# Two mixture-of-experts layers around a Mamba selective-scan layer

A Trainium2 kernel in raw Bass, and a series of changes to it. Each change is traced through the code, then its result is given.

The kernel runs three phases over 8 rows of 512 tokens, each phase a `Block` with one instruction stream per engine, and keeps the residual in `x_sb`. In a mixture-of-experts phase TensorE forms `product` for 18 experts per row from weights and activations that are split into high and low float32r parts, ScalarE applies Silu, VectorE multiplies, Pool makes the low part of the activation, and `down` runs `LAG = 3` experts behind. `Setup` loads and splits the weights in five chunks while the first row starts. The Mamba phase works through 16 states in 8 pairs with `tensor_tensor_scan` on VectorE, while ScalarE and Pool prepare the softplus of the next row. Order between engines comes from semaphores that count up over all rows, several of which start with a credit.

## The inputs

The reference program's inputs, by name, type and shape:

~~~text
L0_attn_hidden_states: float32 [8, 512, 128]
L0_attn_W_in: float32 [128, 256]
L0_attn_W_xproj: float32 [128, 40]
L0_attn_W_dt: float32 [8, 128]
L0_attn_b_dt: float32 [128]
L0_attn_A_log: float32 [128, 16]
L0_attn_D: float32 [128]
L0_attn_W_out: float32 [256, 128]
L0_attn_K_x: float32 [128, 1, 4]
L0_attn_b_x: float32 [128]
L0_attn_K_z: float32 [128, 1, 4]
L0_attn_b_z: float32 [128]
L0_ffn_router_w: float32 [16, 128]
L0_ffn_bias: float32 [16]
L0_ffn_gate_w: float32 [16, 128, 128]
L0_ffn_up_w: float32 [16, 128, 128]
L0_ffn_down_w: float32 [16, 128, 128]
L0_ffn_sh_gate_w: float32 [128, 256]
L0_ffn_sh_up_w: float32 [128, 256]
L0_ffn_sh_down_w: float32 [256, 128]
~~~

## The kernel

This version passes the check below. Parts that the changes do not touch are left out, as marked.

~~~python
import numpy as np
import concourse.bass as bass
from concourse import mybir
from contextlib import ExitStack
FP32 = mybir.dt.float32
F32R = mybir.dt.float32r
BF16 = mybir.dt.bfloat16
ALU = mybir.AluOpType
ACT = mybir.ActivationFunctionType
AX = mybir.AxisListType
P = 128
D = 128
BATCH, SEQ = 8, 512
TT = SEQ // P
E, NSH = 16, 2
NE = E + NSH
GROUPS, TOP_EXPERTS, TOP_GROUPS = 4, 4, 2
EPG = E // GROUPS
ROUTE_SCALE = 2.5
NS, RANK, TAPS = 16, 8, 4
EPS = 1e-5
LAG = 3
PARTS = 3
PAIRS = NS // 2
# ... lines 25 to 27 left out
LN_STEPS = 2 * TT + 1
def run(pieces):
    for _ in pieces:
        pass
class Steps:
    def __init__(self, eng, sem, base):
        self.eng, self.sem, self.base, self.n = eng, sem, base, 0
    def do(self, ins):
        ins.then_inc(self.sem, 1)
        self.n += 1
    def settle(self):
        self.eng.wait_ge(self.sem, self.base + self.n)
    def settle_apart(self):
        self.settle()
        self.eng.sem_inc(self.sem, 1)
        self.n += 1
def program(nc, x_in, w_in, w_xproj, w_dt, b_dt, a_log, d_skip, w_out, k_x, b_x, k_z, b_z,
            router_w, route_bias, gate_w, up_w, down_w, sh_gate_w, sh_up_w, sh_down_w, out):
    ctx = ExitStack()
    with ctx:
        def sb(name, shape, dt=FP32):
            return ctx.enter_context(nc.sbuf_tensor(name, shape, dt))
        def sem(name):
            return ctx.enter_context(nc.semaphore(name))
# ... lines 52 to 63 left out
        bank = [ctx.enter_context(nc.psum_tensor(f"bank{n}", [P, 2, SEQ], FP32)) for n in range(4)]
# ... lines 65 to 116 left out
        z = [sb(f"z{n}", [P, SEQ]) for n in range(2)]
        delta = [sb(f"delta{n}", [P, SEQ]) for n in range(2)]
        du = [sb(f"du{n}", [P, SEQ]) for n in range(2)]
        bc_parts = [sb(f"bc_parts{n}", [P, SEQ], BF16) for n in range(2)]
        y_sb = sb("y_sb", [P, SEQ])
        setup = Setup(nc, ctx, dict(locals()))
        moe_phase(nc, ctx, "f1", dict(locals()), setup, None)
        mamba_phase(nc, ctx, dict(locals()), setup)
        moe_phase(nc, ctx, "f2", dict(locals()), None, out)
class Setup:
    CHUNKS = [(0, NSH), (NE - LAG, NE), (NSH, 6), (6, 10), (10, NE - LAG)]
    DVE_CHUNKS = 3
    SELECTS = 2 * (1 + PARTS)
    def __init__(self, nc, ctx, m):
        self.nc, self.m = nc, m
        def sem(name):
            return ctx.enter_context(nc.semaphore(name))
        self.x_first, self.x_rest = sem("x_first"), sem("x_rest")
        self.router_loaded, self.small_loaded = sem("router_loaded"), sem("small_loaded")
        self.experts_loaded = [sem(f"experts_loaded{n}") for n in range(len(self.CHUNKS))]
        self.idents, self.halves, self.selects = sem("idents"), sem("halves"), sem("selects")
        self.zeroed, self.consts = sem("zeroed"), sem("consts")
        self.selectors_done, self.edges, self.lo_pool = sem("selectors_done"), sem("edges"), sem("lo_pool")
        self.hi_done, self.lo_done, self.taps_done = sem("hi_done"), sem("lo_done"), sem("taps_done")
        self.xp_pe, self.xp_act, self.a_step = sem("xp_pe"), sem("xp_act"), sem("a_step")
    def load(self, sp):
        m = self.m
        x_sb, stage, x_in = m["x_sb"], m["stage"], m["x_in"]
        sp.dma_start(x_sb[:, 1], x_in[0].rearrange("(t p) d -> p t d", p=P)).then_inc(self.x_first, 16)
        sp.dma_start(m["router_sb"][:, :], m["router_w"]).then_inc(self.router_loaded, 16)
        sp.dma_start(m["bias_sb"][:, :, :],
                     m["route_bias"].partition_broadcast(P).unsqueeze(1).broadcast_to([P, TT, E])
                     ).then_inc(self.router_loaded, 16)
        for (a, b), done in zip(self.CHUNKS, self.experts_loaded):
            if a == 0:
                srcs = (m["sh_gate_w"].rearrange("d (q f) -> d q f", q=NSH),
                        m["sh_up_w"].rearrange("d (q f) -> d q f", q=NSH),
                        m["sh_down_w"].rearrange("(q f) d -> f q d", q=NSH))
            else:
                srcs = [m[n][a - NSH:b - NSH].rearrange("e r c -> r e c") for n in ("gate_w", "up_w", "down_w")]
            for n, src in enumerate(srcs):
                sp.dma_start(stage[:, a:b, n, :], src).then_inc(done, 16)
        sp.dma_start(x_sb[:, 2:BATCH + 1], x_in[1:BATCH].rearrange("b (t p) d -> p b t d", p=P)
                     ).then_inc(self.x_rest, 16)
        small = [(m["w_in_sb"][:, :, :], m["w_in"].rearrange("d (h c) -> d h c", h=2)),
                 (m["taps_row"][:, 0].rearrange("p c k -> p (c k)"), m["k_x"].partition_broadcast(P)),
                 (m["taps_row"][:, 1].rearrange("p c k -> p (c k)"), m["k_z"].partition_broadcast(P)),
                 (m["w_xp"][:, :], m["w_xproj"]), (m["w_dt_sb"][:, :], m["w_dt"]),
                 (m["w_out_sb"][:, :, :], m["w_out"].rearrange("(h c) d -> c h d", h=2)),
                 (m["b_x_sb"][:, :], m["b_x"]), (m["b_z_sb"][:, :], m["b_z"]), (m["b_dt_sb"][:, :], m["b_dt"]),
                 (m["d_sb"][:, :], m["d_skip"]), (m["a_log_sb"][:, :], m["a_log"])]
        for dst, src in small:
            sp.dma_start(dst, src).then_inc(self.small_loaded, 16)
        self.small = 16 * len(small)
    def wait_small(self, eng):
        eng.wait_ge(self.small_loaded, self.small)
    def pool_first(self, pool):
        nc, m = self.nc, self.m
        for v in (m["ident"], m["ident_bf"]):
            nc.gpsimd.memset(v[:], 0.0).then_inc(self.idents, 1)
        nc.gpsimd.memset(m["before"][:], 1.0).then_inc(self.idents, 1)
        nc.gpsimd.memset(m["minus_half"][:], -0.5).then_inc(self.halves, 1)
        pool.wait_ge(self.idents, 3)
        for v in (m["ident"], m["ident_bf"]):
            nc.gpsimd.affine_select(out=v[:], in_=v[:], compare_op=ALU.not_equal, fill=1.0, base=0,
                                    pattern=[[-1, P]], channel_multiplier=1).then_inc(self.idents, 1)
        nc.gpsimd.affine_select(out=m["before"][:], in_=m["before"][:], compare_op=ALU.is_gt, fill=0.0, base=0,
                                pattern=[[1, GROUPS], [-1, GROUPS]], channel_multiplier=0).then_inc(self.idents, 1)
        pool.wait_ge(self.halves, 1)
    def pool_zeros(self, pool):
        nc, m = self.nc, self.m
        for v in (m["act_hi"][:].bitcast(FP32), m["act_lo"][:].bitcast(FP32)):
            nc.gpsimd.memset(v, 0.0).then_inc(self.zeroed, 1)
    def pool_second(self, pool):
        nc, m = self.nc, self.m
        steps = Steps(pool, self.selects, 0)
        for v in (m["sel_e_row"], m["sel_n_row"]):
            steps.do(nc.gpsimd.memset(v[:], 0.0))
        for part in range(PARTS):
            steps.settle()
            for v, rows in ((m["sel_e_row"], E), (m["sel_n_row"], 2 * NS)):
                steps.do(nc.gpsimd.affine_select(out=v[:], in_=v[:], compare_op=ALU.not_equal, fill=1.0,
                                                 base=-part * rows, pattern=[[-1, rows]], channel_multiplier=1))
        steps.settle()
        assert steps.n == self.SELECTS
        for v in (m["x_pad"][:, 0:1], m["x_pad"][:, SEQ + 1:SEQ + TAPS - 1], m["bc_parts"][0][:],
                  m["bc_parts"][1][:], m["u"][1][:], m["z"][1][:], m["y_sb"][:]):
            nc.gpsimd.memset(v, 0.0).then_inc(self.edges, 1)
        for n in range(self.DVE_CHUNKS, len(self.CHUNKS)):
            self.low_part(nc.gpsimd, pool, n, self.lo_pool)
        self.wait_small(pool)
        for h in range(2):
            for k in range(TAPS):
                nc.gpsimd.tensor_tensor(m["w_tap"][:, h, k, :], m["w_in_sb"][:, h, :], m["taps_row"][:, h, :, k],
                                        ALU.mult).then_inc(self.taps_done, 1)
    def act_high_parts(self, ae, chunks):
        for n in chunks:
            a, b = self.CHUNKS[n]
            ae.wait_ge(self.experts_loaded[n], 48)
            self.nc.scalar.activation(self.m["w_hi"][:, a:b], self.m["stage"][:, a:b], ACT.Copy
                                      ).then_inc(self.hi_done, 1)
    def act_selector(self, ae, name, rows):
        m = self.m
        ae.wait_ge(self.selects, self.SELECTS)
        self.nc.scalar.activation(m[name][:], m[f"{name}_row"][:].unsqueeze(2).broadcast_to([P, rows, P]),
                                  ACT.Copy).then_inc(self.selectors_done, 1)
    def low_part(self, engine, queue, n, done):
        a, b = self.CHUNKS[n]
        flat = lambda v: v[:, a:b].rearrange("p e n c -> p (e n c)")
        queue.wait_ge(self.hi_done, n + 1)
        engine.tensor_tensor(flat(self.m["w_lo"]), flat(self.m["stage"]),
                             flat(self.m["w_hi"]).bitcast(FP32), ALU.subtract).then_inc(done, 1)
    def dve_low_parts(self, dve, chunks):
        for n in chunks:
            self.low_part(self.nc.vector, dve, n, self.lo_done)
    def pe_wait_parts(self, pe, k):
        for n, (a, _) in enumerate(self.CHUNKS):
            if n == 1:
                a = 0
            if k == a and n < self.DVE_CHUNKS:
                pe.wait_ge(self.lo_done, n + 1)
            elif k == a:
                pe.wait_ge(self.lo_pool, n + 1 - self.DVE_CHUNKS)
    def dve_zeros(self, dve):
        nc, m = self.nc, self.m
        zero = Steps(dve, self.consts, 0)
        for v in (m["x_sb"][:, 0], m["x_sb"][:, BATCH + 1:], m["c_parts"][:]):
            zero.do(nc.vector.memset(v, 0.0))
        zero.do(nc.vector.memset(m["same_tile"][:], 1.0))
        for n, (a, b) in enumerate(LOG1P):
            if n == len(LOG1P) - 1:
                b *= LOG1P_SCALE
            zero.do(nc.vector.memset(m["log_consts"][:, 2 * n:2 * n + 1], a))
            zero.do(nc.vector.memset(m["log_consts"][:, 2 * n + 1:2 * n + 2], b))
        zero.settle()
        zero.do(nc.vector.memset(m["same_tile"][:, :, 0:1], 0.0))
        zero.settle()
    def pe_delta_weight(self, pe, bank):
        nc, m = self.nc, self.m
        self.wait_small(pe)
        nc.tensor.transpose(bank[0:RANK, 0, 0:P], m["w_xp"][:, 0:RANK], m["ident"][:, :]).then_inc(self.xp_pe, 1)
        pe.wait_ge(self.xp_act, 1)
        nc.tensor.matmul(bank[:, 1, 0:P], m["w_xp_t"][:, :], m["w_dt_sb"][:, :], start=True,
                         stop=True).then_inc(self.xp_pe, 1)
    def act_delta_weight(self, ae, bank):
        nc, m = self.nc, self.m
        ae.wait_ge(self.xp_pe, 1)
        nc.scalar.activation(m["w_xp_t"][:, :], bank[0:RANK, 0, 0:P], ACT.Copy).then_inc(self.xp_act, 1)
        ae.wait_ge(self.xp_pe, 2)
        nc.scalar.activation(m["w_delta"][:, :], bank[:, 1, 0:P], ACT.Copy).then_inc(self.xp_act, 1)
    def act_decay_rates(self, ae):
        nc, m = self.nc, self.m
        nc.scalar.activation(m["a_neg"][:, :], m["a_log_sb"][:, :], ACT.Exp).then_inc(self.a_step, 1)
        ae.wait_ge(self.a_step, 1)
        nc.scalar.mul(m["a_neg"][:, :], m["a_neg"][:, :], -1.0).then_inc(self.a_step, 1)
        ae.wait_ge(self.a_step, 2)
def norm_stats(nc, steps, x_sb, slot, stats, mean_var, var_eps, ready):
    for t in range(TT):
        steps.do(nc.vector.bn_stats(stats[:, t, :], x_sb[:, slot, t, :]))
    yield
    steps.settle_apart()
    for t in range(TT):
        steps.do(nc.vector.bn_aggr(mean_var[:, t, :], stats[:, t, :]))
    steps.settle()
    nc.vector.tensor_scalar(var_eps[:, :], mean_var[:, :, 1], EPS, None, ALU.add).then_inc(ready, 1)
    yield
def norm_apply(nc, x_sb, slot, xn, mean_var, rstd, done):
    for t in range(TT):
        nc.vector.tensor_scalar(xn[:, t, :], x_sb[:, slot, t, :], mean_var[:, t, 0:1], rstd[:, t:t + 1],
                                ALU.subtract, ALU.mult).then_inc(done, 1)
def moe_phase(nc, ctx, tag, m, setup, out):
    (x_sb, ident, ident_bf, w_hi, w_lo, xn, stats, mean_var, var_eps, rstd, minus_half, bank, router_sb,
# ... lines 289 to 298 left out
    def sem(name):
        return ctx.enter_context(nc.semaphore(f"{tag}_{name}"))
# ... lines 301 to 314 left out
    ROUTE_STEPS = 34
    with (nc.sbuf_tensor(f"{tag}_x_hi", [P, 2, SEQ], F32R) as x_hi,
          nc.sbuf_tensor(f"{tag}_x_lo", [P, 2, SEQ], F32R) as x_lo, nc.Block() as block):
        @block.sync
        def _(sp):
            if setup:
                setup.load(sp)
            if out is not None:
                rows = out.rearrange("b (t p) d -> b p t d", p=P)
                with sp.Fori(0, BATCH) as i:
                    sp.wait_ge(x_added, i + 2)
                    sp.dma_start(rows[i], x_sb[:, i + 1]).then_inc(stored, 16)
                sp.wait_ge(stored, 16 * BATCH)
        @block.gpsimd
        def _(pool):
            def norm_root(r):
                pool.wait_ge(var_ready, r + 1)
                nc.gpsimd.tensor_tensor(rstd[:, :], var_eps[:, :], minus_half[:, :], ALU.pow).then_inc(rstd_ready, 1)
            if setup:
                setup.pool_first(pool)
                setup.pool_zeros(pool)
            norm_root(0)
            if setup:
                setup.pool_second(pool)
            with pool.Fori(0, BATCH // 2) as turn:
                for q in range(2):
                    i = turn * 2 + q
                    for k in range(NE):
                        if k == 3:
                            norm_root(i + 1)
                        g = i * NE + k
                        pool.wait_ge(hi_ready, g + 1)
                        nc.gpsimd.tensor_tensor(act_lo[:, k % 3], act[:, k % 2], act_hi[:, k % 3].bitcast(FP32),
                                                ALU.subtract).then_inc(lo_ready, 1)
        @block.scalar
        def _(ae):
            nc.scalar.preload_act_table_set("silu_and_others")
            def copy_xt(r):
                ae.wait_ge(xt_ready, r + 1)
                nc.scalar.activation(xt[:, :], misc, ACT.Copy).then_inc(xt_copied, 1)
            def tanh(r):
                ae.wait_ge(logits_ready, r + 1)
                nc.scalar.activation(th[:].rearrange("p t e -> p (t e)"), misc[:, 0:TT * E], ACT.Tanh,
                                     scale=0.5).then_inc(tanh_ready, 1)
            def read_acc(i):
                nc.scalar.activation(out_t[:, :], acc, ACT.Copy, scale=0.5).then_inc(acc_read, 1)
            copy_xt(0)
            if setup:
                setup.act_high_parts(ae, [0])
            tanh(0)
            if setup:
                setup.act_high_parts(ae, [1])
                setup.act_selector(ae, "sel_e", E)
                setup.act_high_parts(ae, [2, 3, 4])
                setup.act_selector(ae, "sel_n", 2 * NS)
            with ae.Fori(0, BATCH // 2) as turn:
                for q in range(2):
                    i = turn * 2 + q
                    for k in range(NE):
                        g = i * NE + k
                        if k == 1:
                            ae.wait_ge(ct_ready, i + 1)
                            nc.scalar.activation(c_t[:, :], misc_bf[:, 0:SEQ], ACT.Copy).then_inc(ct_copied, 1)
                        ae.wait_ge(h_ready, g + 1)
                        ae.wait_ge(act_ready, g + 1)
                        nc.scalar.activation(sg[:, k % 2], h_bank[:, k % 2], ACT.Silu).then_inc(sg_ready, 1)
                        for j in ([k - 1] if k else []) + ([k] if k == NE - 1 else []):
                            ae.wait_ge(act_ready, i * NE + j + 3)
                            ae.wait_ge(down_done, i * NE + j + LAG - 1)
                            nc.scalar.activation(act_hi[:, j % 3], act[:, j % 2], ACT.Copy).then_inc(hi_ready, 1)
                        if k == LAG - 1:
                            ae.wait_ge(down_done, i * NE + LAG + 1)
                            read_acc(i)
                        if k == 6:
                            ae.wait_ge(x_split, 2 * i + 2)
                            copy_xt(i + 1)
                        if k == 8:
                            tanh(i + 1)
            if setup:
                setup.act_delta_weight(ae, c_bank)
            ae.wait_ge(down_done, BATCH * NE + LAG + 1)
            ae.wait_ge(ot_ready, BATCH)
            read_acc(BATCH)
        @block.vector
        def _(dve):
# ... lines 400 to 404 left out
            def stats_of(r, slot):
                steps = Steps(dve, norm_step, r * LN_STEPS)
                return norm_stats(nc, steps, x_sb, slot, stats, mean_var, var_eps, var_ready)
            def apply_to(r, slot):
                dve.wait_ge(rstd_ready, r + 1)
                norm_apply(nc, x_sb, slot, xn, mean_var, rstd, xn_ready)
            def route(r, first=False):
# ... lines 412 to 497 left out
                nc.vector.tensor_tensor(c_parts[:, :, 2 * E:3 * E], rest[:], c_parts[:, :, E:2 * E],
                                        ALU.subtract).then_inc(parts_ready, 1)
                assert s.n == ROUTE_STEPS, s.n
                yield
            def split_x(r, q):
                dve.wait_ge(xt_copied, r + 1)
                nc.vector.tensor_copy(x_hi[:, q], xt[:, :]).then_inc(x_split, 1)
                yield
                dve.wait_ge(x_split, 2 * r + 1)
                nc.vector.tensor_tensor(x_lo[:, q], xt[:, :], x_hi[:, q].bitcast(FP32),
                                        ALU.subtract).then_inc(x_split, 1)
                yield
            def add_rows(i):
                dve.wait_ge(ot_ready, i + 1)
                nc.vector.tensor_tensor(x_sb[:, i], x_sb[:, i], misc.rearrange("p (t d) -> p t d", t=TT),
                                        ALU.add).then_inc(x_added, 1)
            if setup:
                dve.wait_ge(setup.x_first, 16)
            run(stats_of(0, 1))
            apply_to(0, 1)
            if setup:
                setup.dve_zeros(dve)
                dve.wait_ge(setup.router_loaded, 32)
                dve.wait_ge(setup.idents, 6)
            run(split_x(0, 0))
            if setup:
                setup.dve_low_parts(dve, [0])
            run(route(0, first=True))
            if setup:
                setup.dve_low_parts(dve, range(1, setup.DVE_CHUNKS))
                dve.wait_ge(setup.x_rest, 16)
            with dve.Fori(0, BATCH // 2) as turn:
                for q in range(2):
                    i = turn * 2 + q
                    norming, routing, splitting = stats_of(i + 1, i + 2), route(i + 1), split_x(i + 1, 1 - q)
                    for k in range(NE):
                        g = i * NE + k
                        dve.wait_ge(sg_ready, g + 3)
                        if k >= NSH:
                            r = i * E + (k - NSH)
                            dve.wait_ge(cb_ready, r + 1)
                            nc.vector.tensor_tensor(sg[:, k % 2], sg[:, k % 2], c_bank[:, k % 2],
                                                    ALU.mult).then_inc(w_done, 1)
                        dve.wait_ge(u_ready, g + 1)
                        if k >= NSH:
                            dve.wait_ge(w_done, r + 3)
                        dve.wait_ge(lo_ready, g + LAG - 1)
                        nc.vector.tensor_tensor(act[:, k % 2], sg[:, k % 2], u_bank[:, k % 2],
                                                ALU.mult).then_inc(act_ready, 1)
                        if k in (1, 2):
                            next(norming)
# ... lines 549 to 562 left out
        def _(pe):
            def transpose_xn(r):
                pe.wait_ge(xn_ready, TT * (r + 1))
                for t in range(TT):
                    last = nc.tensor.transpose(misc[:, t * P:(t + 1) * P], xn[:, t, :], ident[:, :])
                last.then_inc(xt_ready, 1)
            def logits(r):
                pe.wait_ge(xt_copied, r + 1)
                for t in range(TT):
                    last = nc.tensor.matmul(misc[:, t * E:(t + 1) * E], xt[:, t * P:(t + 1) * P],
                                            router_sb[:, :], start=True, stop=True)
                last.then_inc(logits_ready, 1)
            def transpose_parts(r):
                pe.wait_ge(tanh_ready, r + 1)
                pe.wait_ge(parts_ready, r + 1)
                for t in range(TT):
                    last = nc.tensor.transpose(misc_bf[:, t * P:(t + 1) * P], c_parts[:, t, :], ident_bf[:, :])
                last.then_inc(ct_ready, 1)
            def down(i, k):
                j = k % NE
                pe.wait_ge(lo_ready, i * NE + k + 1 + LAG)
                if k == 0:
                    pe.wait_ge(acc_read, i + 1)
# ... lines 586 to 591 left out
            def transpose_out(i):
                pe.wait_ge(acc_read, i + 1)
                for t in range(TT):
                    last = nc.tensor.transpose(misc[:, t * P:(t + 1) * P], out_t[:, t * P:(t + 1) * P], ident[:, :])
                last.then_inc(ot_ready, 1)
            def product(dst, n, k, q, new_row=None):
                if new_row is not None:
                    pe.wait_ge(x_split, 2 * new_row + 1)
                nc.tensor.matmul(dst, w_hi[:, k, n, :], x_hi[:, q], start=True, stop=False)
                nc.tensor.matmul(dst, w_lo[:, k, n, :], x_hi[:, q], start=False, stop=False)
                if new_row is not None:
                    pe.wait_ge(x_split, 2 * new_row + 2)
                return nc.tensor.matmul(dst, w_hi[:, k, n, :], x_lo[:, q], start=False, stop=True)
            if setup:
                pe.wait_ge(setup.idents, 6)
            transpose_xn(0)
            if setup:
                pe.wait_ge(setup.router_loaded, 32)
            logits(0)
            if setup:
                pe.wait_ge(setup.zeroed, 2)
                pe.wait_ge(setup.hi_done, 1)
                pe.wait_ge(setup.selectors_done, 1)
            nc.tensor.matmul(acc, w_hi[:, 0, 2, :], act_hi[:, 1], start=True, stop=True)
            with pe.Fori(0, BATCH // 2) as turn:
                for q in range(2):
                    i = turn * 2 + q
                    for k in range(NE):
                        g = i * NE + k
                        if setup:
                            setup.pe_wait_parts(pe, k)
                        pe.wait_ge(sg_ready, g + 1)
                        product(h_bank[:, k % 2], 0, k, q, i if k == 0 else None).then_inc(h_ready, 1)
                        if k < LAG:
                            down(i, k - LAG)
                        pe.wait_ge(act_ready, g + 1)
# ... lines 628 to 652 left out
def mamba_phase(nc, ctx, m, setup):
# ... lines 654 to 663 left out
    def place(*shape):
        n = int(np.prod(shape))
        at[0] += n
        v = room[:, at[0] - n:at[0]]
        return v.rearrange("p (a s l) -> p a s l", a=shape[0], s=shape[1]) if len(shape) == 3 else (
            v.rearrange("p (s l) -> p s l", s=shape[0]) if len(shape) == 2 else v)
# ... lines 670 to 677 left out
    def sem(name):
        return ctx.enter_context(nc.semaphore(f"mb_{name}"))
# ... lines 680 to 683 left out
    first_part, rest_ready, second_part, parts_ready = (
        sem("first_part"), sem("rest_ready"), sem("second_part"), sem("parts_ready"))
    soft_act, soft_pool, du_ready = sem("soft_act"), sem("soft_pool"), sem("du_ready")
    b_ready, c_ready, decay_ready = sem("b_ready"), sem("c_ready"), sem("decay_ready")
    in_done = sem("in_done")
    scan_done = sem("scan_done")
    mul_done = sem("mul_done")
    sum_done = sem("sum_done")
    out_ready = sem("out_ready")
    x_added = sem("x_added")
    y_ready, zeroed = sem("y_ready"), sem("zeroed")
    pair_added = sem("pair_added")
    ACT_SOFT, POOL_SOFT = 11, 5
    SOFT_PIECES = (0, 0, 0, 1, 2, 2, 1, 0)
    with nc.sbuf_tensor("states", [P, 2, 2, SEQ], FP32) as states, nc.Block() as block:
        @block.gpsimd
        def _(pool):
            def norm_root(r):
                pool.wait_ge(var_ready, r + 1)
                nc.gpsimd.tensor_tensor(rstd[:, :], var_eps[:, :], minus_half[:, :], ALU.pow).then_inc(rstd_ready, 1)
            def soft(r, q):
                count = Steps(pool, soft_pool, r * POOL_SOFT)
                pool.wait_ge(soft_act, (r + 1) * ACT_SOFT)
                product = soft_e
                for factor in soft_factors:
                    count.settle()
                    count.do(nc.gpsimd.tensor_tensor(soft_e, product, factor, ALU.mult))
                    yield
                count.settle()
                count.do(nc.gpsimd.tensor_tensor(delta[q][:, :], soft_e, soft_relu, ALU.add))
                assert count.n == POOL_SOFT
                yield
                count.settle()
                nc.gpsimd.tensor_tensor(du[q][:, :], delta[q][:, :], u[q][:, :], ALU.mult).then_inc(du_ready, 1)
                yield
            norm_root(0)
            norm_root(1)
            run(soft(0, 0))
            with pool.Fori(0, BATCH // 2) as turn:
                for q in range(2):
                    i = turn * 2 + q
                    softening = soft(i + 1, 1 - q)
                    for n in range(PAIRS):
                        pool.wait_ge(mul_done, i * PAIRS + n + 3)
                        both = state_c[:, n % 2]
                        nc.gpsimd.tensor_tensor(both[:, 0], both[:, 0], both[:, 1], ALU.add).then_inc(pair_added, 1)
                        if n == 3:
                            norm_root(i + 2)
                        for _ in range(SOFT_PIECES[n]):
                            next(softening)
        @block.scalar
        def _(ae):
            def copy_xt(r):
                ae.wait_ge(xt_ready, r + 1)
                nc.scalar.activation(x_pad[:, 1:SEQ + 1], misc, ACT.Copy).then_inc(xt_copied, 1)
            def gelu(r, h, dst, bias):
                ae.wait_ge(conv_ready, 2 * r + 1 + h)
                nc.scalar.activation(dst[:, :], front[:, h, :], ACT.Gelu, bias=bias[:, 0:1]).then_inc(gated, 1)
                nc.scalar.preload_act_table_set("exp_and_others")
            def parts(r, q):
                ae.wait_ge(bc_ready, r + 1)
                nc.scalar.activation(bc_parts[q][0:2 * NS, :], front[0:2 * NS, 0, :], ACT.Copy).then_inc(first_part, 1)
                yield
                ae.wait_ge(rest_ready, r + 1)
                nc.scalar.activation(second[0:2 * NS, :], rest[0:2 * NS, :], ACT.Copy).then_inc(second_part, 1)
                yield
                nc.scalar.activation(bc_parts[q][2 * NS:4 * NS, :], rest[0:2 * NS, :], ACT.Copy).then_inc(parts_ready, 1)
                yield
            def soft(r):
                s = Steps(ae, soft_act, r * ACT_SOFT)
                ae.wait_ge(dt_ready, r + 1)
                s.do(nc.scalar.activation(soft_abs, front[:, 1, :], ACT.Abs, bias=b_dt_sb[:, 0:1]))
                s.do(nc.scalar.activation(soft_relu, front[:, 1, :], ACT.Relu, bias=b_dt_sb[:, 0:1]))
                s.settle()
                s.do(nc.scalar.activation(soft_e, soft_abs, ACT.Exp, scale=-1.0))
                s.settle()
                yield
                for n, factor in enumerate(soft_factors):
                    s.do(nc.scalar.activation(factor, soft_e, ACT.Square, bias=log_consts[:, 2 * n:2 * n + 1]))
                s.settle()
                yield
                for n, factor in enumerate(soft_factors):
                    scale = LOG1P_SCALE if n == len(soft_factors) - 1 else 1.0
                    s.do(nc.scalar.activation(factor, factor, ACT.Identity, scale=scale,
                                              bias=log_consts[:, 2 * n + 1:2 * n + 2]))
                assert s.n == ACT_SOFT
                yield
            def decays(i, n, q):
                ae.wait_ge(scan_done, i * PAIRS + n + 1)
                if n == 0:
                    ae.wait_ge(soft_pool, (i + 1) * POOL_SOFT)
                for s in range(2):
                    nc.scalar.activation(decay[:, n % 2, s, 1:SEQ], delta[q][:, 1:SEQ], ACT.Exp,
                                         scale=a_neg[:, 2 * n + s:2 * n + s + 1]).then_inc(decay_ready, 1)
            setup.act_decay_rates(ae)
            copy_xt(0)
            gelu(0, 0, u[0], b_x_sb)
            run(soft(0))
            run(parts(0, 0))
            gelu(0, 1, z[0], b_z_sb)
            copy_xt(1)
            ae.wait_ge(zeroed, 3)
            decays(0, 0, 0)
            with ae.Fori(0, BATCH // 2) as turn:
                for q in range(2):
                    i = turn * 2 + q
                    for n in range(PAIRS):
                        if n < PAIRS - 1:
                            decays(i, n + 1, q)
                        else:
                            decays(i + 1, 0, 1 - q)
                        if n == 1:
                            ae.wait_ge(y_ready, i + 1)
                            gelu(i + 1, 0, u[1 - q], b_x_sb)
                        if n == 2:
                            ae.wait_ge(soft_pool, (i + 1) * POOL_SOFT)
                            softening, splitting = soft(i + 1), parts(i + 1, 1 - q)
                        if n in (2, 3):
# ... lines 802 to 809 left out
                            copy_xt(i + 2)
        @block.vector
        def _(dve):
            def stats_of(r, slot):
                steps = Steps(dve, norm_step, r * LN_STEPS)
                return norm_stats(nc, steps, x_sb, slot, stats, mean_var, var_eps, var_ready)
            def apply_to(r, slot):
                dve.wait_ge(rstd_ready, r + 1)
                norm_apply(nc, x_sb, slot, xn, mean_var, rstd, xn_ready)
            def parts(r, q):
                dve.wait_ge(first_part, r + 1)
                nc.vector.tensor_tensor(rest[0:2 * NS, :], front[0:2 * NS, 0, :], bc_parts[q][0:2 * NS, :],
                                        ALU.subtract).then_inc(rest_ready, 1)
                yield
                dve.wait_ge(second_part, r + 1)
                nc.vector.tensor_tensor(bc_parts[q][4 * NS:6 * NS, :], rest[0:2 * NS, :], second[0:2 * NS, :],
                                        ALU.subtract).then_inc(parts_ready, 1)
                yield
            dve.sem_inc(scan_done, 2)
            dve.sem_inc(mul_done, 2)
            for credited in (sum_done, pair_added, out_ready, x_added):
                dve.sem_inc(credited, 1)
            for v in (decay[:, 0, :, 0:1], decay[:, 1, :, 0:1], state_c[:, 1, 0]):
                nc.vector.memset(v, 0.0).then_inc(zeroed, 1)
            run(stats_of(0, 1))
            apply_to(0, 1)
            run(stats_of(1, 2))
            dve.wait_ge(xt_ready, 1)
            apply_to(1, 2)
            run(parts(0, 0))
            def input_of(g, n, q):
                dve.wait_ge(b_ready, g + 1)
                dve.wait_ge(scan_done, g + 1)
                nc.vector.tensor_tensor(state_in[n % 2], du[q][:, :].unsqueeze(1).broadcast_to([P, 2, SEQ]),
                                        b_bank[:], ALU.mult).then_inc(in_done, 1)
            def finish_y(i, q):
                dve.wait_ge(sum_done, i * PAIRS + 2)
                dve.wait_ge(out_ready, i + 1)
                nc.vector.scalar_tensor_tensor(y_sb[:, :], u[q][:, :], d_sb[:, 0:1], y_acc,
                                               ALU.mult, ALU.add).then_inc(y_ready, 1)
            dve.wait_ge(du_ready, 1)
            input_of(0, 0, 0)
            with dve.Fori(0, BATCH // 2) as turn:
                for q in range(2):
                    i = turn * 2 + q
                    splitting = parts(i + 1, 1 - q)
                    for n in range(PAIRS):
                        g = i * PAIRS + n
                        dve.wait_ge(decay_ready, 2 * g + 2)
                        dve.wait_ge(in_done, g + 1)
                        dve.wait_ge(mul_done, g + 1)
                        nc.vector.tensor_tensor_scan(
                            states[:, n % 2].rearrange("p s l -> p (s l)"),
                            decay[:, n % 2].rearrange("p s l -> p (s l)"),
                            state_in[n % 2].rearrange("p s l -> p (s l)"), 0.0, ALU.mult, ALU.add
                        ).then_inc(scan_done, 1)
                        if n == 1:
                            finish_y(i, 1 - q)
                        if n == PAIRS - 1:
                            dve.wait_ge(du_ready, i + 2)
                        input_of(g + 1, n + 1, q if n < PAIRS - 1 else 1 - q)
                        dve.wait_ge(c_ready, g + 1)
                        dve.wait_ge(scan_done, g + 3)
                        dve.wait_ge(sum_done, g + 1)
                        nc.vector.tensor_tensor(state_c[:, n % 2], states[:, n % 2], c_bank[:],
                                                ALU.mult).then_inc(mul_done, 1)
                        if n == 2:
                            run(stats_of(i + 2, i + 3))
                        if n in (4, 5):
                            next(splitting)
                        if n == 5:
                            dve.wait_ge(out_ready, i + 2)
                            nc.vector.tensor_tensor(x_sb[:, i], x_sb[:, i],
                                                    misc.rearrange("p (t d) -> p t d", t=TT),
                                                    ALU.add).then_inc(x_added, 1)
                        if n == 6:
                            dve.wait_ge(xt_ready, i + 2)
                            apply_to(i + 2, i + 3)
            finish_y(BATCH, 1)
            dve.wait_ge(out_ready, BATCH + 2)
            nc.vector.tensor_tensor(x_sb[:, BATCH], x_sb[:, BATCH], misc.rearrange("p (t d) -> p t d", t=TT),
                                    ALU.add).then_inc(x_added, 1)
            dve.wait_ge(x_added, BATCH + 2)
        @block.tensor
        def _(pe):
            def transpose_xn(r):
                pe.wait_ge(x_added, r)
                pe.wait_ge(xn_ready, TT * (r + 1))
                for t in range(TT):
                    last = nc.tensor.transpose(misc[:, t * P:(t + 1) * P], xn[:, t, :], ident[:, :])
                last.then_inc(xt_ready, 1)
            def conv(r, h, taps):
                pe.wait_ge(xt_copied, r + 1)
                for k in taps:
                    last = nc.tensor.matmul(front[:, h, :], w_tap[:, h, k, :], x_pad[:, k:k + SEQ],
                                            start=(k == 0), stop=(k == TAPS - 1))
                if TAPS - 1 in taps:
                    last.then_inc(conv_ready, 1)
            def project_bc(r, q):
                pe.wait_ge(gated, 2 * r + 1)
                nc.tensor.matmul(front[0:2 * NS, 0, :], w_xp[:, RANK:], u[q][:, :], start=True,
                                 stop=True).then_inc(bc_ready, 1)
            def project_delta(r, q):
                nc.tensor.matmul(front[:, 1, :], w_delta[:, :], u[q][:, :], start=True,
                                 stop=True).then_inc(dt_ready, 1)
            def spread(dst, i, n, q, c):
                for s in range(2):
                    last = nc.tensor.matmul(dst[:, s, :], sel_n[:, c * NS + 2 * n + s, :], bc_parts[q][:, :],
                                            start=True, stop=True)
                return last
            def add_states(g, n):
                pe.wait_ge(pair_added, g + 2)
                nc.tensor.matmul(y_acc, ident[:, :], state_c[:, n % 2, 0, :], start=(n == 0),
                                 stop=(n == PAIRS - 1), skip_group_check=True).then_inc(sum_done, 1)
            def project_out(i, q, tiles):
                pe.wait_ge(y_ready, i + 1)
                for t in tiles:
                    cols = slice(t * P, (t + 1) * P)
                    nc.tensor.matmul(misc[:, cols], y_sb[:, cols], w_out_sb[:, 0, :], start=True, stop=False)
                    last = nc.tensor.matmul(misc[:, cols], z[1 - q][:, cols], w_out_sb[:, 1, :], start=False,
                                            stop=True)
                if TT - 1 in tiles:
                    last.then_inc(out_ready, 1)
            setup.wait_small(pe)
            pe.wait_ge(setup.taps_done, 2 * TAPS)
            transpose_xn(0)
            conv(0, 0, range(TAPS))
            project_bc(0, 0)
            project_delta(0, 0)
            pe.wait_ge(soft_act, 2)
            conv(0, 1, range(TAPS))
            transpose_xn(1)
            pe.wait_ge(parts_ready, 2)
            spread(b_bank, 0, 0, 0, 0).then_inc(b_ready, 1)
            pe.wait_ge(zeroed, 3)
            nc.tensor.matmul(y_acc, ident[:, :], state_c[:, 1, 0, :], start=True, stop=False, skip_group_check=True)
            with pe.Fori(0, BATCH // 2) as turn:
                for q in range(2):
# ... lines 948 to 955 left out
                    for n in range(PAIRS):
# ... lines 957 to 960 left out
                        else:
                            pe.wait_ge(parts_ready, 2 * (i + 2))
                            spread(b_bank, i, 0, 1 - q, 0).then_inc(b_ready, 1)
                        if n == 3:
                            pe.wait_ge(xt_copied, i + 2)
                        if n == 5:
                            pe.wait_ge(soft_act, (i + 1) * ACT_SOFT + 2)
                        if n in first:
                            first[n]()
# ... lines 970 to 979 left out
_INS = ["L0_attn_hidden_states", "L0_attn_W_in", "L0_attn_W_xproj", "L0_attn_W_dt", "L0_attn_b_dt",
# ... lines 981 to 983 left out
_COLUMNS = {"L0_attn_b_dt", "L0_attn_D", "L0_attn_b_x", "L0_attn_b_z"}
def kernel(**inputs):
# ... lines 986 to 989 left out
    for name in _INS:
# ... lines 991 to 999 left out
        args.append(nc.dram_tensor(f"in_{name}", a.shape, mybir.dt.from_np(a.dtype), kind="ExternalInput").ap())
    args.append(nc.dram_tensor("out_0", (BATCH, SEQ, D), FP32, kind="ExternalOutput").ap())
# ... lines 1002 to 1005 left out
~~~

## The check

Each version is built for the chip and then run in the instruction-level simulator with its race detector on. The run must end, and the outputs must be finite and agree with the reference within bounds. A version can fail by a data race (a PSUM bank conflict among them), a semaphore race, a deadlock, NaN or inf, wrong values, a read of memory that it has not written, or a refusal by the build. The simulator fills memory that was never written with NaN and refuses most reads of bytes that still belong to an earlier tile.

## Change 1, to the kernel above

~~~diff
--- before.py
+++ after.py
@@ -136,7 +136,7 @@
         self.experts_loaded = [sem(f"experts_loaded{n}") for n in range(len(self.CHUNKS))]
         self.idents, self.halves, self.selects = sem("idents"), sem("halves"), sem("selects")
         self.zeroed, self.consts = sem("zeroed"), sem("consts")
-        self.selectors_done, self.edges, self.lo_pool = sem("selectors_done"), sem("edges"), sem("lo_pool")
+        self.sel_e_done, self.sel_n_done, self.lo_pool = sem("sel_e_done"), sem("sel_n_done"), sem("lo_pool")
         self.hi_done, self.lo_done, self.taps_done = sem("hi_done"), sem("lo_done"), sem("taps_done")
         self.xp_pe, self.xp_act, self.a_step = sem("xp_pe"), sem("xp_act"), sem("a_step")
     def load(self, sp):
@@ -199,9 +199,11 @@
                                                  base=-part * rows, pattern=[[-1, rows]], channel_multiplier=1))
         steps.settle()
         assert steps.n == self.SELECTS
+        nc.gpsimd.tensor_copy(m["sel_n"][:], m["sel_n_row"][:].unsqueeze(2).broadcast_to([P, 2 * NS, P])
+                              ).then_inc(self.sel_n_done, 1)
         for v in (m["x_pad"][:, 0:1], m["x_pad"][:, SEQ + 1:SEQ + TAPS - 1], m["bc_parts"][0][:],
                   m["bc_parts"][1][:], m["u"][1][:], m["z"][1][:], m["y_sb"][:]):
-            nc.gpsimd.memset(v, 0.0).then_inc(self.edges, 1)
+            nc.gpsimd.memset(v, 0.0).then_inc(self.sel_n_done, 1)
         for n in range(self.DVE_CHUNKS, len(self.CHUNKS)):
             self.low_part(nc.gpsimd, pool, n, self.lo_pool)
         self.wait_small(pool)
@@ -215,11 +217,10 @@
             ae.wait_ge(self.experts_loaded[n], 48)
             self.nc.scalar.activation(self.m["w_hi"][:, a:b], self.m["stage"][:, a:b], ACT.Copy
                                       ).then_inc(self.hi_done, 1)
-    def act_selector(self, ae, name, rows):
-        m = self.m
+    def act_selector(self, ae):
         ae.wait_ge(self.selects, self.SELECTS)
-        self.nc.scalar.activation(m[name][:], m[f"{name}_row"][:].unsqueeze(2).broadcast_to([P, rows, P]),
-                                  ACT.Copy).then_inc(self.selectors_done, 1)
+        self.nc.scalar.activation(self.m["sel_e"][:], self.m["sel_e_row"][:].unsqueeze(2).broadcast_to([P, E, P]),
+                                  ACT.Copy).then_inc(self.sel_e_done, 1)
     def low_part(self, engine, queue, n, done):
         a, b = self.CHUNKS[n]
         flat = lambda v: v[:, a:b].rearrange("p e n c -> p (e n c)")
@@ -364,9 +365,8 @@
             tanh(0)
             if setup:
                 setup.act_high_parts(ae, [1])
-                setup.act_selector(ae, "sel_e", E)
+                setup.act_selector(ae)
                 setup.act_high_parts(ae, [2, 3, 4])
-                setup.act_selector(ae, "sel_n", 2 * NS)
             with ae.Fori(0, BATCH // 2) as turn:
                 for q in range(2):
                     i = turn * 2 + q
@@ -611,7 +611,7 @@
             if setup:
                 pe.wait_ge(setup.zeroed, 2)
                 pe.wait_ge(setup.hi_done, 1)
-                pe.wait_ge(setup.selectors_done, 1)
+                pe.wait_ge(setup.sel_e_done, 1)
             nc.tensor.matmul(acc, w_hi[:, 0, 2, :], act_hi[:, 1], start=True, stop=True)
             with pe.Fori(0, BATCH // 2) as turn:
                 for q in range(2):
~~~

The change builds `sel_n` on the Pool queue with a `tensor_copy` in `pool_second` instead of a ScalarE activation, and replaces `selectors_done` and `edges` with `sel_e_done` and `sel_n_done`. Two things are to be checked: whether the `tensor_copy` reads `sel_n_row` only after its last `affine_select` has finished, and whether every reader of `sel_e` and `sel_n` is ordered after the instruction that writes it.

`pool_second` issues two memsets and then, for each of `PARTS = 3`, two `affine_select`s through `steps.do`, which makes 8 increments of `selects`. The last `steps.settle()` holds Pool's queue until `selects` is 8, and the `tensor_copy` is issued after it. So `sel_n_row` is complete on every Q7 core before the copy reads it.

`sel_e` is written by the ScalarE activation, which waits for the same 8 and takes `sel_e_done` to 1. PE waits for `setup.sel_e_done, 1` before its expert loop.

`sel_n` is read by `spread` in `mamba_phase`. PE first runs `pe.wait_ge(setup.taps_done, 2 * TAPS)`, a count of 8, one for each `w_tap` multiply, and all eight stand behind the copy on Pool's queue. The Trainium skill's "GPSIMD Engine Reference" says that a Q7 core starts the next instruction once it has finished its share of the one before, and that an instruction completes when all eight cores are done. The eighth `taps_done` therefore implies the copy.

Verdict: it passes the check.

Result: the version passed the check.

## Change 2, to the kernel above

~~~diff
--- before.py
+++ after.py
@@ -694,6 +694,7 @@
     y_ready, zeroed = sem("y_ready"), sem("zeroed")
     pair_added = sem("pair_added")
     ACT_SOFT, POOL_SOFT = 11, 5
+    SQUARES = 7
     SOFT_PIECES = (0, 0, 0, 1, 2, 2, 1, 0)
     with nc.sbuf_tensor("states", [P, 2, 2, SEQ], FP32) as states, nc.Block() as block:
         @block.gpsimd
@@ -716,9 +717,13 @@
                 count.settle()
                 nc.gpsimd.tensor_tensor(du[q][:, :], delta[q][:, :], u[q][:, :], ALU.mult).then_inc(du_ready, 1)
                 yield
+            def third_part(r, q):
+                pool.wait_ge(second_part, r + 1)
+                nc.gpsimd.tensor_tensor(bc_parts[q][4 * NS:6 * NS, :], rest[0:2 * NS, :], second[0:2 * NS, :],
+                                        ALU.subtract).then_inc(parts_ready, 1)
             norm_root(0)
             norm_root(1)
-            run(soft(0, 0))
+            third_part(0, 0)
             with pool.Fori(0, BATCH // 2) as turn:
                 for q in range(2):
                     i = turn * 2 + q
@@ -731,6 +736,8 @@
                             norm_root(i + 2)
                         for _ in range(SOFT_PIECES[n]):
                             next(softening)
+                        if n == 6:
+                            third_part(i + 1, 1 - q)
         @block.scalar
         def _(ae):
             def copy_xt(r):
@@ -778,12 +785,15 @@
             setup.act_decay_rates(ae)
             copy_xt(0)
             gelu(0, 0, u[0], b_x_sb)
-            run(soft(0))
+            softening = soft(0)
+            next(softening)
+            next(softening)
+            ae.sem_inc(soft_act, ACT_SOFT - SQUARES)
             run(parts(0, 0))
+            ae.wait_ge(zeroed, 3)
+            decays(0, 0, 0)
             gelu(0, 1, z[0], b_z_sb)
             copy_xt(1)
-            ae.wait_ge(zeroed, 3)
-            decays(0, 0, 0)
             with ae.Fori(0, BATCH // 2) as turn:
                 for q in range(2):
                     i = turn * 2 + q
@@ -816,15 +826,22 @@
             def apply_to(r, slot):
                 dve.wait_ge(rstd_ready, r + 1)
                 norm_apply(nc, x_sb, slot, xn, mean_var, rstd, xn_ready)
-            def parts(r, q):
+            def rest_of_parts(r, q):
                 dve.wait_ge(first_part, r + 1)
                 nc.vector.tensor_tensor(rest[0:2 * NS, :], front[0:2 * NS, 0, :], bc_parts[q][0:2 * NS, :],
                                         ALU.subtract).then_inc(rest_ready, 1)
-                yield
-                dve.wait_ge(second_part, r + 1)
-                nc.vector.tensor_tensor(bc_parts[q][4 * NS:6 * NS, :], rest[0:2 * NS, :], second[0:2 * NS, :],
-                                        ALU.subtract).then_inc(parts_ready, 1)
-                yield
+            def first_soft():
+                count = Steps(dve, soft_pool, 0)
+                dve.wait_ge(soft_act, SQUARES)
+                for (_, b), square in zip(LOG1P, soft_factors):
+                    count.settle()
+                    count.do(nc.vector.scalar_tensor_tensor(soft_e, square, b, soft_e, ALU.add, ALU.mult))
+                count.settle()
+                count.do(nc.vector.scalar_tensor_tensor(delta[0][:, :], soft_e, LOG1P_SCALE, soft_relu,
+                                                        ALU.mult, ALU.add))
+                assert count.n == POOL_SOFT
+                count.settle()
+                nc.vector.tensor_tensor(du[0][:, :], delta[0][:, :], u[0][:, :], ALU.mult).then_inc(du_ready, 1)
             dve.sem_inc(scan_done, 2)
             dve.sem_inc(mul_done, 2)
             for credited in (sum_done, pair_added, out_ready, x_added):
@@ -836,7 +853,8 @@
             run(stats_of(1, 2))
             dve.wait_ge(xt_ready, 1)
             apply_to(1, 2)
-            run(parts(0, 0))
+            rest_of_parts(0, 0)
+            first_soft()
             def input_of(g, n, q):
                 dve.wait_ge(b_ready, g + 1)
                 dve.wait_ge(scan_done, g + 1)
@@ -852,7 +870,6 @@
             with dve.Fori(0, BATCH // 2) as turn:
                 for q in range(2):
                     i = turn * 2 + q
-                    splitting = parts(i + 1, 1 - q)
                     for n in range(PAIRS):
                         g = i * PAIRS + n
                         dve.wait_ge(decay_ready, 2 * g + 2)
@@ -875,8 +892,8 @@
                                                 ALU.mult).then_inc(mul_done, 1)
                         if n == 2:
                             run(stats_of(i + 2, i + 3))
-                        if n in (4, 5):
-                            next(splitting)
+                        if n == 4:
+                            rest_of_parts(i + 1, 1 - q)
                         if n == 5:
                             dve.wait_ge(out_ready, i + 2)
                             nc.vector.tensor_tensor(x_sb[:, i], x_sb[:, i],
~~~

The change moves the first row's softplus tail to VectorE in `first_soft`, moves the third `bc_parts` piece to Pool in `third_part`, and reorders ScalarE's prologue. Two things are to be checked: whether `third_part` is ordered against every write of `rest` and `second` and every `spread` of `bc_parts`, and whether `soft_act` and `soft_pool` reach the counts that later rounds assume.

`third_part` waits for `second_part, r + 1`, which ScalarE raises after writing `second`, and that activation waits for `rest_ready`. Its inputs are complete, and its `parts_ready` is one of the two per row that `spread` waits for.

In the loop it is called at n = 6, after the piece from `SOFT_PIECES[6]`. Pieces 1 + 2 + 2 have gone before, so this sixth one is the `du` multiply, which increments `du_ready`. Pool's one wait between the two is `second_part`; its chain runs through VectorE's `rest_of_parts` at n = 4, before VectorE waits for `du_ready` at n = 7. `du` spans 128 partitions, so Q7 core 4 writes 64 to 79. `third_part` has 32 rows whose inputs start at partition 0, on core 0, so core 0's output rows land on 64 to 79. The Trainium skill's "GPSIMD Engine Reference" says that consecutive Pool instructions are no barrier between cores. Two cores can write the same 16 partitions at once, a hazard although the bytes differ.

The counts agree: `soft_act` gets 7 + 4 = 11 and `soft_pool` 5. The unordered Pool pair remains.

Verdict: it fails with a data race.

Result: the version failed with a data race.

~~~text
RaceCondition: Serialization hazard (Pool instruction with Q7 core 4 writing SBUF partitions 64-79 then Pool instruction with Q7 core 0 writing SBUF partitions 64-79): the earlier instruction is Pool instruction #209 and engine Pool is only synchronized with Pool instructions through #207 when the current instruction issues; two Q7 cores both reading, or both writing, the same 16 SBUF partitions at the same time can corrupt data and hang the Pool engine (seen on trn2 hardware). Make the Pool engine wait for the earlier instruction's completion before it issues the current one.
Earlier instruction:
[cut]
~~~

## Change 3, on top of change 1

~~~diff
--- before.py
+++ after.py
@@ -232,8 +232,6 @@
             self.low_part(self.nc.vector, dve, n, self.lo_done)
     def pe_wait_parts(self, pe, k):
         for n, (a, _) in enumerate(self.CHUNKS):
-            if n == 1:
-                a = 0
             if k == a and n < self.DVE_CHUNKS:
                 pe.wait_ge(self.lo_done, n + 1)
             elif k == a:
~~~

The change removes from `pe_wait_parts` the override that treats chunk 1 as starting at expert 0, leaving `CHUNKS` as it is. Two things are to be checked: whether the first `down` calls, at `k < LAG`, read `w_hi` and `w_lo` only after chunk 1 has been split, and whether each `product` is preceded by a wait that covers its chunk.

At k = 0 only `n = 0` matches, so PE waits for `lo_done` at 1. Chunk 1 is (15, 18) and is waited for at k = 15. Yet `down(0, -3)` at k = 0 has `j = k % NE` = 15, and at k = 1 it has 16. Its `lo_ready` wait asks for 1, while VectorE's first `act` multiply asks for 2, so that count stands before any expert is computed.

The `w_hi` activation for experts 15 to 17 stands ahead of the `sel_e` activation on ScalarE's strict FIFO queue, and PE has waited for `sel_e_done`. `w_lo` has no such cover. VectorE issues `dve_low_parts(dve, [0])`, then all of `route(0, first=True)` with its 34 steps, and only then chunk 1. Once `lo_done` is 1, PE has three matmuls of `product` to issue before `down` reads `w_lo` for expert 15, which is still unwritten.

Each `product` is covered: k = 0 by `lo_done` 1, k = 2 by 3, k = 6 and 10 by `lo_pool` 1 and 2, k = 15 by `lo_done` 2. The early `down` reads memory not yet written.

Verdict: it reads memory that it has not written, or goes out of bounds.

Result: the version read memory that it had not written, or went out of bounds.

~~~text
RuntimeError: Attempt to read data for sbuf tensor w_lo (id: 10) accessed memory that's uninitialized
~~~

## Change 4, on top of change 1

~~~diff
--- before.py
+++ after.py
@@ -124,7 +124,7 @@
         mamba_phase(nc, ctx, dict(locals()), setup)
         moe_phase(nc, ctx, "f2", dict(locals()), None, out)
 class Setup:
-    CHUNKS = [(0, NSH), (NE - LAG, NE), (NSH, 6), (6, 10), (10, NE - LAG)]
+    CHUNKS = [(0, NSH)] + [(NSH + n, NSH + n + 4) for n in range(0, E, 4)]
     DVE_CHUNKS = 3
     SELECTS = 2 * (1 + PARTS)
     def __init__(self, nc, ctx, m):
@@ -232,8 +232,6 @@
             self.low_part(self.nc.vector, dve, n, self.lo_done)
     def pe_wait_parts(self, pe, k):
         for n, (a, _) in enumerate(self.CHUNKS):
-            if n == 1:
-                a = 0
             if k == a and n < self.DVE_CHUNKS:
                 pe.wait_ge(self.lo_done, n + 1)
             elif k == a:
~~~

The change puts `CHUNKS` in ascending expert order and removes the chunk 1 override from `pe_wait_parts`, so each chunk is waited for at its first expert. Two things are to be checked: whether each `product` finds its chunk's `w_lo` complete at that wait, and whether the `w_hi` and `w_lo` slices used by the first row's `down(i, k - LAG)` are written before they are read.

The chunks are (0, 2), (2, 6), (6, 10), (10, 14) and (14, 18). PE waits at k = 0, 2 and 6 for `lo_done` 1, 2 and 3, and at k = 10 and 14 for `lo_pool` 1 and 2. `low_part` writes chunk n of `w_lo` after `hi_done, n + 1`, so each `product` finds its chunk complete.

`down(0, -3)` runs at k = 0 with `j = k % NE` = 15, which is in chunk 4, and that chunk's wait stands at k = 14. Before this `down`, PE has waited for `hi_done` 1, `sel_e_done` 1 and `lo_done` 1. Its own wait, `lo_ready` at 1, is below the 2 that VectorE's first `act` multiply asks for, so it comes from no finished expert.

After the `sel_e` activation ScalarE still has chunks 2, 3 and 4 to copy, each behind `experts_loaded[n], 48`, and of the expert loads SP issues chunk 4's three last. Between its `lo_done` wait and `down`, PE issues only the three matmuls of `product`. It reads `w_hi` for expert 15 before ScalarE has written it; `w_lo`, computed from it, is missing too.

Verdict: it reads memory that it has not written, or goes out of bounds.

Result: the version read memory that it had not written, or went out of bounds.

~~~text
RuntimeError: Attempt to read data for sbuf tensor w_hi (id: 9) accessed memory that's uninitialized
~~~

## Change 5, to the kernel above

~~~diff
--- before.py
+++ after.py
@@ -694,6 +694,7 @@
     y_ready, zeroed = sem("y_ready"), sem("zeroed")
     pair_added = sem("pair_added")
     ACT_SOFT, POOL_SOFT = 11, 5
+    SQUARES = 7
     SOFT_PIECES = (0, 0, 0, 1, 2, 2, 1, 0)
     with nc.sbuf_tensor("states", [P, 2, 2, SEQ], FP32) as states, nc.Block() as block:
         @block.gpsimd
@@ -718,7 +719,6 @@
                 yield
             norm_root(0)
             norm_root(1)
-            run(soft(0, 0))
             with pool.Fori(0, BATCH // 2) as turn:
                 for q in range(2):
                     i = turn * 2 + q
@@ -778,12 +778,16 @@
             setup.act_decay_rates(ae)
             copy_xt(0)
             gelu(0, 0, u[0], b_x_sb)
-            run(soft(0))
-            run(parts(0, 0))
+            softening, splitting = soft(0), parts(0, 0)
+            next(softening)
+            next(splitting)
+            next(softening)
+            ae.sem_inc(soft_act, ACT_SOFT - SQUARES)
+            run(splitting)
+            ae.wait_ge(zeroed, 3)
+            decays(0, 0, 0)
             gelu(0, 1, z[0], b_z_sb)
             copy_xt(1)
-            ae.wait_ge(zeroed, 3)
-            decays(0, 0, 0)
             with ae.Fori(0, BATCH // 2) as turn:
                 for q in range(2):
                     i = turn * 2 + q
@@ -825,6 +829,18 @@
                 nc.vector.tensor_tensor(bc_parts[q][4 * NS:6 * NS, :], rest[0:2 * NS, :], second[0:2 * NS, :],
                                         ALU.subtract).then_inc(parts_ready, 1)
                 yield
+            def first_soft():
+                count = Steps(dve, soft_pool, 0)
+                dve.wait_ge(soft_act, SQUARES)
+                for (_, b), square in zip(LOG1P, soft_factors):
+                    count.settle()
+                    count.do(nc.vector.scalar_tensor_tensor(soft_e, square, b, soft_e, ALU.add, ALU.mult))
+                count.settle()
+                count.do(nc.vector.scalar_tensor_tensor(delta[0][:, :], soft_e, LOG1P_SCALE, soft_relu,
+                                                        ALU.mult, ALU.add))
+                assert count.n == POOL_SOFT
+                count.settle()
+                nc.vector.tensor_tensor(du[0][:, :], delta[0][:, :], u[0][:, :], ALU.mult).then_inc(du_ready, 1)
             dve.sem_inc(scan_done, 2)
             dve.sem_inc(mul_done, 2)
             for credited in (sum_done, pair_added, out_ready, x_added):
@@ -836,7 +852,10 @@
             run(stats_of(1, 2))
             dve.wait_ge(xt_ready, 1)
             apply_to(1, 2)
-            run(parts(0, 0))
+            splitting = parts(0, 0)
+            next(splitting)
+            first_soft()
+            next(splitting)
             def input_of(g, n, q):
                 dve.wait_ge(b_ready, g + 1)
                 dve.wait_ge(scan_done, g + 1)
~~~

The change computes the first row's `delta` and `du` on VectorE in `first_soft` instead of Pool's `soft(0, 0)`, and interleaves and reorders ScalarE's prologue to match. Two things are to be checked: whether `soft_act` and `soft_pool` end the prologue at the counts that the loop's `soft` rounds start from, and whether the prologue's waits among ScalarE, VectorE and TensorE form no cycle.

`soft(0)` on ScalarE makes 3 increments of `soft_act` in its first piece and 4 squares in its second, and settles at 7 before the `sem_inc` of `ACT_SOFT - SQUARES` = 4. The count ends at 11, the base of `soft(1)`. `first_soft` waits for 7, which only the seven completed activations give, and adds 4 + 1 = 5 to `soft_pool`, the base of Pool's `soft(1)`. It adds each `b` to a plain square and applies `LOG1P_SCALE` at the end, the same product. ScalarE's next `soft` waits for `soft_pool` 5 before it rewrites the factors.

ScalarE raises `first_part`, then the squares, then waits for `rest_ready`, which VectorE gives in a piece that waits for `first_part` alone. It raises `second_part` before `decays` waits for `soft_pool` 5. VectorE needs `first_part`, `soft_act` 7 and `second_part`, all issued ahead of that wait.

TensorE needs `soft_act` 2, `xn_ready` 8 from `apply_to(1, 2)`, which VectorE issues earlier, and `parts_ready` 2. `gelu(0, 1, ...)` and `copy_xt(1)` need TensorE work that stands before its `parts_ready` wait. No circle closes.

Verdict: it passes the check.

Result: the version passed the check.

## Change 6, on top of change 5

~~~diff
--- before.py
+++ after.py
@@ -778,16 +778,12 @@
             setup.act_decay_rates(ae)
             copy_xt(0)
             gelu(0, 0, u[0], b_x_sb)
-            softening, splitting = soft(0), parts(0, 0)
-            next(softening)
-            next(splitting)
-            next(softening)
-            ae.sem_inc(soft_act, ACT_SOFT - SQUARES)
-            run(splitting)
+            run(soft(0))
+            run(parts(0, 0))
+            gelu(0, 1, z[0], b_z_sb)
+            copy_xt(1)
             ae.wait_ge(zeroed, 3)
             decays(0, 0, 0)
-            gelu(0, 1, z[0], b_z_sb)
-            copy_xt(1)
             with ae.Fori(0, BATCH // 2) as turn:
                 for q in range(2):
                     i = turn * 2 + q
~~~

The change returns ScalarE's prologue to `run(soft(0))`, `run(parts(0, 0))`, `gelu`, `copy_xt` and `decays`, while VectorE keeps `first_soft`. Two things are to be checked: whether `soft_factors` hold the values that `first_soft` expects, unmodified while it reads them, and whether the order of `first_part`, `soft_act` and `soft_pool` signals lets both engines proceed.

`run(soft(0))` issues all eleven activations: three, then four `Square`s, then four `Identity` activations that overwrite each factor in place. Three factors become square + b, and the last, with scale and bias both multiplied, becomes `LOG1P_SCALE` * (square + b). The Trainium skill's "PSUM — Partial Sum Buffer" page calls ScalarE's queue strict FIFO, and `parts(0, 0)` stands behind `soft(0)`. VectorE waits for `first_part` before its `rest` subtraction and `first_soft`, so it reads the rewritten factors. `ALU.add` with `b` then gives square + 2b three times and `LOG1P_SCALE` * (square + b) + b once, and the last instruction multiplies by `LOG1P_SCALE` again.

The signals do let both engines proceed. `soft_act` is 11, above `SQUARES`, and equals the base of the next round without a `sem_inc`. VectorE answers `first_part` with `rest_ready`, ScalarE raises `second_part`, and `decays` finds `soft_pool` at 5 once `first_soft` is done.

So the run ends, but `delta[0]` and `du[0]` of the first row are built from a different product. The decays and scan inputs of batch row 0 are wrong.

Verdict: it gives wrong values.

Result: the version gave wrong values.

~~~text
output 0 (8, 512, 128): relative error 3.168e-02 (under 2e-2 is asked for); farthest at (0, 355, 36): -0.4704681634902954 for 7.244135856628418
~~~
